# A change to a kernel

A Trainium2 kernel in Tile for eight cores. Each change is traced through the code before it is run; then its result is given, and at the end why.

## The inputs

From the reference program:

~~~python
kernel_name = 'mk_prb_d1_jaxref_r8_0d6f52'
_drawn_inputs = setup_float32
def setup_float32(seed: int=0):
    np.random.seed(seed)
    _w = jnp.asarray
    def _L0_attn_setup():
        import jax, jax.numpy as jnp
        import numpy as np
        DIM_IN, DIM_K, DIM_V, N_QUERY = (128, 128, 128, 8)
        def _kaiming_uniform(key, shape):
            fan_in = shape[-2] if len(shape) > 1 else shape[-1]
            gain = 1.0 / np.sqrt(3.0)
            bound = gain * np.sqrt(3.0 / fan_in)
            return jax.random.uniform(key, shape, jnp.float32, -bound, bound)
        key = jax.random.key(0)
        kx, kq, kk, kv, ko = jax.random.split(key, 5)
        x = jax.random.normal(kx, (4, 256, DIM_IN), dtype=jnp.float32)
        proj_q = _kaiming_uniform(kq, (N_QUERY, DIM_IN, DIM_K))
        proj_k = _kaiming_uniform(kk, (DIM_IN, DIM_K))
        proj_v = _kaiming_uniform(kv, (DIM_IN, DIM_V))
        proj_o = _kaiming_uniform(ko, (N_QUERY, DIM_IN, DIM_V))
        return {'x': x, 'proj_q': proj_q, 'proj_k': proj_k, 'proj_v': proj_v, 'proj_o': proj_o}
    _L0_attn_in = _L0_attn_setup()
    def _L0_ffn_setup():
        import jax, jax.numpy as jnp
        import numpy as np
        A, M, H = (4, 128, 128)
        E, N = (8, 512)
        key = jax.random.key(0)
        kx, k1, k2 = jax.random.split(key, 3)
        x = jax.random.normal(kx, (A, M, H), dtype=jnp.float32)
        w1 = jax.random.normal(k1, (E, H, N), dtype=jnp.float32) * 0.02
        w2 = jax.random.normal(k2, (E, N, H), dtype=jnp.float32) * 0.02
        return {'x': x, 'w1': w1, 'w2': w2}
    _L0_ffn_in = _L0_ffn_setup()
    _d = {'L0_attn_x': _L0_attn_in['x'], 'L0_attn_proj_q': _L0_attn_in['proj_q'], 'L0_attn_proj_k': _L0_attn_in['proj_k'], 'L0_attn_proj_v': _L0_attn_in['proj_v'], 'L0_attn_proj_o': _L0_attn_in['proj_o'], 'L0_ffn_w1': _L0_ffn_in['w1'], 'L0_ffn_w2': _L0_ffn_in['w2']}
    _x0 = _d['L0_attn_x']
    _d['L0_attn_x'] = jax.random.normal(jax.random.fold_in(jax.random.key(0), 1), (8, 1024, 128), dtype=_x0.dtype)
    del _x0
    return _d
def setup_float32(seed=0):
    import zlib
    import numpy as np
    out = dict(_drawn_inputs(seed))
    spreads = {}
    factors = {}
    for name, (base, spread) in spreads.items():
        noise = np.random.default_rng([zlib.crc32(name.encode()), seed]).standard_normal(out[name].shape)
        drawn = base * np.exp(spread * noise) if base else spread * noise
        out[name] = jnp.asarray(drawn.astype(out[name].dtype))
    for name, factor in factors.items():
        out[name] = (out[name] * factor).astype(out[name].dtype)
    return out
def setup_inputs():
    return {k: jnp.asarray(v).astype(jnp.bfloat16) for k, v in setup_float32(0).items()}
~~~

## The kernel

This version passes the check below.

~~~python
from contextlib import ExitStack
import concourse.bass as bass
from concourse import mybir
from concourse.libnrt import PhysicalAddress, get_dma_mask_from_physical, logical_to_physical_core_id
from concourse.masks import make_identity
BF = mybir.dt.bfloat16
F32 = mybir.dt.float32
ACT = mybir.ActivationFunctionType
ALU = mybir.AluOpType
ET = mybir.EngineType
CORES = ("core_a", "core_b", "hbm")
NH = 8
NB = 8
CB = 2
NC = NB // CB
CQ = CB * 128
SHIFT = 50.0
LIMIT = 110.0 ** 2
AX = mybir.AxisListType.X
GROUP = [list(range(8))]
def input_shard_spec():
    return {
        "L0_attn_x": (CORES, None, None),
        "L0_ffn_w1": (CORES, None, None),
        "L0_ffn_w2": (CORES, None, None),
    }
def kernel(tc, ins, outs):
    nc = tc.nc
    x = ins["L0_attn_x"][0].rearrange("(p j) d -> p j d", j=NB)
    wq, wk = ins["L0_attn_proj_q"], ins["L0_attn_proj_k"]
    wv, wo = ins["L0_attn_proj_v"], ins["L0_attn_proj_o"]
    w1, w2 = ins["L0_ffn_w1"][0], ins["L0_ffn_w2"][0]
    out = outs[0][:, :, :].rearrange("r (p j) d -> p r (j d)", j=NB)
    with ExitStack() as ctx:
        const = ctx.enter_context(tc.sbuf_pool(name="const", bufs=1))
        ptp = ctx.enter_context(tc.sbuf_pool(name="ptp", bufs=4))
        small = ctx.enter_context(tc.sbuf_pool(name="small", bufs=4))
        ring = ctx.enter_context(tc.psum_pool(name="ring", bufs=3))
        accp = ctx.enter_context(tc.psum_pool(name="accp", bufs=2))
        def ctile(shape, dt, name):
            return const.tile(shape, dt, name=name)
        xt = ctile([128, NB, 128], BF, "xt")
        wk_t = ctile([128, 128], BF, "wk_t")
        wv_t = ctile([128, 128], BF, "wv_t")
        wo_t = ctile([128, 4, 2, 128], BF, "wo_t")
        wq_t = ctile([128, NH, 128], BF, "wq_t")
        w1_t = ctile([128, 512], BF, "w1_t")
        w2_t = ctile([128, 4, 128], BF, "w2_t")
        wor = wo[:, :, :].rearrange("(a two) d v -> a (two d) v", two=2).rearrange("a (p e) v -> p a e v", e=2)
        wqr = wq[:, :, :].rearrange("h d k -> d h k")
        nc.sync.dma_start(out=xt[:, 0:4], in_=x[:, 0:4])
        nc.scalar.dma_start(out=xt[:, 4:8], in_=x[:, 4:8])
        nc.sync.dma_start(out=wo_t[:], in_=wor)
        nc.scalar.dma_start(out=wv_t[:], in_=wv[:, :])
        nc.scalar.preload_act_table_set("natural_log_exp_and_others")
        nc.sync.dma_start(out=wk_t[:], in_=wk[:, :])
        nc.sync.dma_start(out=wq_t[:, 0:4], in_=wqr[:, 0:4])
        nc.sync.dma_start(out=wq_t[:, 4:8], in_=wqr[:, 4:8])
        nc.sync.dma_start(out=w1_t[:], in_=w1[:, :])
        nc.sync.dma_start(out=w2_t[:], in_=w2[:, :].rearrange("(c n) h -> n c h", n=128))
        warm = ctile([128, 512], BF, "warm")
        nc.vector.memset(warm[:], 0.0)
        eps_t = ctile([128, 1], F32, "eps_t")
        nc.vector.memset(eps_t[:], 1e-5)
        ident = ctile([128, 128], BF, "ident")
        make_identity(nc, ident[:])
        va = ctile([128, NB, NH, 130], BF, "va")
        nc.gpsimd.memset(va[:, :, :, 128:129], 1.0)
        ones = ctile([128, 1], BF, "ones")
        nc.vector.memset(ones[:], 1.0)
        mean_w = ctile([128, 1], BF, "mean_w")
        nc.vector.memset(mean_w[:], 1.0 / 512)
        xn = ctile([128, NB, 128], BF, "xn")
        xnT = ctile([128, NB, 128], BF, "xnT")
        xnTf = xnT[:].rearrange("p j t -> p (j t)")
        kT = ctile([128, NB, 128], BF, "kT")
        qT = ctile([128, NH, 1024], BF, "qT")
        sq = ctile([128, NH, 1024], BF, "sq")
        sqk = ctile([128, 1024], BF, "sqk")
        alpha = ctile([128, 1], F32, "alpha")
        good = ctile([128, 1], mybir.dt.int32, "good")
        xbar = ctile([128, 1], BF, "xbar")
        nkbar = ctile([128, 1], F32, "nkbar")
        yacc = ctile([128, NB, 128], F32, "yacc")
        yout = ctile([128, NB, 128], BF, "yout")
        every = ctile([128, NC, 8, CQ], BF, "every")
        woT = ctile([128, 1152], BF, "woT")
        bw = ctile([128, NH, 128], BF, "bw")
        ge = ctile([128, 128], BF, "ge")
        gall = ctile([128, 8, 128], BF, "gall")
        g_t = ctile([128, 128], BF, "g_t")
        def slot(dt=F32):
            return ring.tile([128, 1024], dt, name="slot", tag="slot")
        def flat(ap):
            return ap.rearrange("p a b -> p (a b)")
        cc = ctx.enter_context(tc.collective(replica_groups=GROUP, shared_outs=[gall[:], every[:]], sems=1 + NC))
        ctx.enter_context(tc.manual_schedule(engines={ET.PE, ET.Activation, ET.DVE, ET.SP}))
        st = ctile([128, NB, 6], F32, "st")
        mv = ctile([128, NB, 2], F32, "mv")
        lnv = ctile([128, NB], F32, "lnv")
        rstd = ctile([128, NB], F32, "rstd")
        def stats(js):
            for j in js:
                nc.vector.bn_stats(st[:, j], xt[:, j])
        def aggr(js):
            for j in js:
                nc.vector.bn_aggr(mv[:, j], st[:, j])
            sl = slice(js[0], js[-1] + 1)
            nc.scalar.activation(lnv[:, sl], mv[:, sl, 1], ACT.Ln, bias=eps_t[:])
            nc.scalar.activation(rstd[:, sl], lnv[:, sl], ACT.Exp, scale=-0.5)
        def apply(js):
            for j in js:
                nc.vector.tensor_scalar(xn[:, j], xt[:, j], mv[:, j, 0:1], rstd[:, j:j + 1],
                                        ALU.subtract, ALU.mult)
        def transposes(u):
            xps[u] = slot(BF)
            for i in range(4):
                nc.tensor.transpose(xps[u][:, i * 128:(i + 1) * 128], xn[:, 4 * u + i], ident[:])
        def evac_transposes(u):
            nc.vector.tensor_copy(xnTf[:, u * 512:(u + 1) * 512], xps[u][:, 0:512])
        xps = {}
        def wo_transposes(u):
            ps = slot(BF)
            if u == 0:
                nc.tensor.transpose(ps[:, 0:128], wv_t[:], ident[:])
            for i in range(4):
                nc.tensor.transpose(ps[:, 128 + i * 128:256 + i * 128], wo_t[:, 2 * u + i // 2, i % 2], ident[:])
            if u == 0:
                nc.scalar.copy(woT[:, 0:640], ps[:, 0:640])
            else:
                nc.scalar.copy(woT[:, 640:1152], ps[:, 128:640])
        def bw_half(u):
            ps = slot()
            rhs = woT[:, 128 + u * 512:640 + u * 512].rearrange("v (a e p) -> v a p e", a=2, e=2)
            nc.tensor.matmul(ps[:, 0:512], woT[:, 0:128], rhs, start=True, stop=True)
            nc.scalar.copy(flat(bw[:, 4 * u:4 * u + 4]), ps[:, 0:512])
        ps = slot()
        for i in range(7):
            nc.tensor.matmul(ps[:, 0:512], warm[:, 0:128], warm[:], start=True, stop=True)
        stats(range(0, 4))
        aggr(range(0, 4))
        stats(range(4, 8))
        wo_transposes(0)
        apply(range(0, 4))
        bw_half(0)
        transposes(0)
        aggr(range(4, 8))
        evac_transposes(0)
        kps = accp.tile([128, 512], F32, name="acc", tag="acc")
        for j in range(4):
            nc.tensor.matmul(kps[:, 0:1], xn[:, j], mean_w[:], start=(j == 0), stop=(j == 3))
        nc.vector.tensor_copy(xbar[:], kps[:, 0:1])
        nc.tensor.matmul(kps[:, 1:2], wk_t[:], xbar[:], start=True, stop=True)
        nc.vector.tensor_scalar(nkbar[:], kps[:, 1:2], -1.0, None, ALU.mult)
        items = []
        def evac_to(eng, dst, src):
            if eng == "a":
                nc.scalar.copy(dst, src)
            else:
                nc.vector.tensor_copy(dst, src)
        def keys(u):
            ps = accp.tile([128, 512], F32, name="acc", tag="acc")
            nc.tensor.matmul(ps[:], wk_t[:], xnTf[:, u * 512:(u + 1) * 512], start=True, stop=True)
            nc.scalar.activation(flat(kT[:, 4 * u:4 * u + 4]), ps[:], ACT.Identity, bias=nkbar[:])
        def q_first(u, eng):
            ps = slot()
            for i in range(4):
                nc.tensor.matmul(ps[:, i * CQ:(i + 1) * CQ], wq_t[:, 4 * u + i], xnTf[:, 0:CQ], start=True, stop=True)
            evac_to(eng, qT[:, 4 * u:4 * u + 4, 0:CQ], ps[:].rearrange("p (h q) -> p h q", h=4))
        def q_item(h, eng):
            def fill(ps):
                nc.tensor.matmul(ps[:, 0:512], wq_t[:, h], xnTf[:, CQ:CQ + 512], start=True, stop=True)
                nc.tensor.matmul(ps[:, 512:768], wq_t[:, h], xnTf[:, CQ + 512:1024], start=True, stop=True)
            def evac(ps):
                evac_to(eng, qT[:, h, CQ:1024], ps[:, 0:768])
                nc.gpsimd.tensor_tensor(sq[:, h, CQ:1024], qT[:, h, CQ:1024], qT[:, h, CQ:1024], ALU.mult)
            items.append((fill, evac, None))
        def v_item(j, eng):
            def fill(ps):
                for u in range(2):
                    nc.tensor.matmul(ps[:, u * 512:(u + 1) * 512], xnT[:, j], flat(bw[:, 4 * u:4 * u + 4]),
                                     start=True, stop=True)
            def evac(ps):
                evac_to(eng, va[:, j, :, 0:128], ps[:].rearrange("p (h d) -> p h d", h=NH))
            items.append((fill, evac, None))
        def run(item):
            ps = slot()
            item[0](ps)
            item[1](ps)
        nm = ctile([128, 2], BF, "nm")
        nmax = ctile([128, 2, 2], F32, "nmax")
        def bound(step, blocks, ps):
            n = len(blocks)
            for i, b in enumerate(blocks):
                nc.tensor.matmul(ps[:, i:i + 1], b, ones[:], start=True, stop=True)
            nk = 8 if step == 0 else 0
            nc.vector.reduce_max(nm[:, 0:1], ps[:, nk:n], axis=AX)
            if nk:
                nc.vector.reduce_max(nm[:, 1:2], ps[:, 0:nk], axis=AX)
            for k in range(2 if nk else 1):
                nc.tensor.matmul(ps[:, 128 + k * 128:256 + k * 128], nm[:, k:k + 1].to_broadcast([128, 128]), ident[:],
                                 start=True, stop=True)
            m = 2 if nk else 1
            nc.vector.reduce_max(nmax[:, step, 0:m], ps[:, 128:128 + m * 128].rearrange("p (k t) -> p k t", k=m),
                                 axis=AX)
            nc.vector.tensor_scalar(alpha[:] if nk else good[:], nmax[:, step, 0:1], nmax[:, 0, 1:2], LIMIT,
                                    ALU.mult, ALU.is_le)
            if not nk:
                nc.vector.tensor_scalar(good[:], good[:], alpha[:], None, ALU.mult)
        def square(dst, src):
            nc.vector.tensor_tensor(dst, src, src, ALU.mult)
        accs = {}
        def s_item(h, c, s):
            state = {}
            def fill(ps):
                for i in range(4):
                    nc.tensor.matmul(ps[:, i * CQ:(i + 1) * CQ], kT[:, s * 4 + i], qT[:, h, c * CQ:(c + 1) * CQ],
                                     start=True, stop=True)
            def evac(ps):
                state["pt"] = pt = ptp.tile([128, 4, CQ], BF, name="pt", tag="pt")
                nc.scalar.activation(flat(pt[:]), ps[:], ACT.Exp, bias=-SHIFT, scale=alpha[:] if c == 0 else 1.0)
            def post():
                pt = state["pt"]
                if s == 0:
                    accs[h, c] = accp.tile([128, 512], F32, name="acc", tag="acc")
                acc = accs[h, c]
                for i in range(4):
                    kb = s * 4 + i
                    for qb in range(CB):
                        nc.tensor.matmul(acc[:, qb * 129:(qb + 1) * 129], pt[:, i, qb * 128:(qb + 1) * 128],
                                         va[:, kb, h, 0:129], start=(kb == 0 and qb == 0),
                                         stop=(kb == NB - 1 and qb == CB - 1), skip_group_check=True)
                if s == 1:
                    finish(h, c)
            items.append((fill, evac, post))
        def ffn_fill(ps):
            for j in range(NB):
                nc.tensor.matmul(ps[:, j * 128:(j + 1) * 128], xnT[:, j], g_t[:], start=True, stop=True)
        def ffn_item():
            def evac(ps):
                nc.vector.tensor_tensor(flat(yacc[:, 0:CB]), ps[:, 0:CQ], flat(yacc[:, 0:CB]), ALU.add)
                nc.vector.tensor_tensor(flat(yacc[:, CB:NB]), ps[:, CQ:1024], flat(xt[:, CB:NB]), ALU.add)
            items.append((ffn_fill, evac, None))
        def bound_item():
            def fill(ps):
                bound(1, [sq[:, h, q * 128:(q + 1) * 128] for h in range(NH) for q in range(CB, NB)], ps)
            items.append((fill, lambda ps: None, None))
        def slow_path():
            ps = slot()
            ffn_fill(ps)
            nc.vector.tensor_tensor(flat(yacc[:]), ps[:], flat(xt[:]), ALU.add)
            m = ctile([128, 1], F32, "slow_m")
            r = ctile([128, 1], F32, "slow_r")
            pb = ctile([128, NB, 128], BF, "slow_p")
            pT = ctile([128, NB, 128], BF, "slow_pT")
            for h in range(NH):
                for b in range(NB):
                    ps = slot()
                    for u in range(2):
                        nc.tensor.matmul(ps[:, u * 512:(u + 1) * 512], qT[:, h, b * 128:(b + 1) * 128],
                                         flat(kT[:, 4 * u:4 * u + 4]), start=True, stop=True)
                    nc.vector.reduce_max(m[:], ps[:], axis=AX, negate=True)
                    nc.scalar.activation(flat(pb[:]), ps[:], ACT.Exp, bias=m[:])
                    pp = slot(BF)
                    for kb in range(NB):
                        nc.tensor.transpose(pp[:, kb * 128:(kb + 1) * 128], pb[:, kb], ident[:])
                    nc.vector.tensor_copy(flat(pT[:]), pp[:])
                    acc = accp.tile([128, 512], F32, name="acc", tag="acc")
                    for kb in range(NB):
                        nc.tensor.matmul(acc[:, 0:129], pT[:, kb], va[:, kb, h, 0:129],
                                         start=(kb == 0), stop=(kb == NB - 1))
                    nc.vector.reciprocal(r[:], acc[:, 128:129])
                    nc.vector.scalar_tensor_tensor(yacc[:, b], acc[:, 0:128], r[:], yacc[:, b], ALU.mult, ALU.add)
            nc.vector.memset(kT[:], 0.0)
            nc.vector.memset(va[:, :, :, 0:128], 0.0)
        def finish(h, c):
            acc = accs.pop((h, c))
            rl = small.tile([128, CB], F32, name="rl", tag="rl")
            a = acc[:, 0:CB * 129].rearrange("p (j d) -> p j d", j=CB)
            nc.vector.reciprocal(rl[:], a[:, :, 128])
            for i in range(CB):
                b = c * CB + i
                prev = xt[:, b] if c == 0 and h == 0 else yacc[:, b]
                nc.vector.scalar_tensor_tensor(yout[:, b] if h == NH - 1 else yacc[:, b],
                                               a[:, i, 0:128], rl[:, i:i + 1], prev, ALU.mult, ALU.add)
            if h == NH - 1:
                gather(c)
        def ffn_weights():
            w1T = ctile([128, 4, 128], BF, "w1T")
            ps = slot(BF)
            for c in range(4):
                nc.tensor.transpose(ps[:, c * 128:(c + 1) * 128], w1_t[:, c * 128:(c + 1) * 128], ident[:])
            nc.vector.tensor_copy(flat(w1T[:]), ps[:, 0:512])
            def second():
                ps = slot()
                for c in range(4):
                    nc.tensor.matmul(ps[:, 0:128], w1T[:, c], w2_t[:, c], start=(c == 0), stop=(c == 3))
                nc.vector.tensor_copy(ge[:], ps[:, 0:128])
                inc = cc.remote_dma_broadcast_einops(gall[:], ge[:], remote_sem=cc.sems[0], repeat="R p f -> S p R f")
                cc.wait_inc(cc.sems[0], inc, acquire=[gall[:]])
                gs = ctile([128, 4, 128], F32, "gs")
                nc.gpsimd.tensor_tensor(gs[:], gall[:, 0:4], gall[:, 4:8], ALU.add)
                nc.gpsimd.tensor_tensor(gs[:, 0:2], gs[:, 0:2], gs[:, 2:4], ALU.add)
                nc.gpsimd.tensor_tensor(g_t[:], gs[:, 0], gs[:, 1], ALU.add)
            return second
        def gather(c):
            mine = flat(yout[:, c * CB:(c + 1) * CB])
            cols = slice(c * CQ, (c + 1) * CQ)
            nc.sync.dma_start(out=out[:, 0, cols], in_=mine)
            for arm in tc.SwitchCoreId([ET.Pool, ET.SP], n=256):
                rank = arm.logical % 8
                phys = [logical_to_physical_core_id(arm.logical - rank + r, arm.node_id_4) for r in range(8)]
                root = [p for p in range(128) if physical(p, arm.node_id_4) == arm.logical - rank][0]
                masks = {}
                for r in range(1, 8):
                    p = [p for p in range(128) if physical(p, arm.node_id_4) == arm.logical - rank + r][0]
                    masks[r] = get_dma_mask_from_physical(p, root)
                if rank == 0:
                    total = sum(bin(m).count("1") for m in masks.values())
                    cc.wait_inc(cc.sems[1 + c], total, acquire=[every[:, c]])
                    nc.sync.dma_start(out=out[:, 1:8, cols], in_=every[:, c, 1:8])
                else:
                    pa = PhysicalAddress.from_phys(root, node_id=arm.node_id_4)
                    cc.remote_dma(every[:, c, rank], mine, remote_sem=cc.sems[1 + c],
                                  pid=pa.pnc, routing_id=pa.rid, dma_engine_mask=masks[rank])
        def physical(p, node):
            from concourse.libnrt import physical_to_logical_core_id
            return physical_to_logical_core_id(p, node)
        keys(0)
        apply(range(4, 8))
        q_first(0, "a")
        wo_transposes(1)
        bw_half(1)
        v_item(0, "a")
        run(items.pop())
        q_first(1, "a")
        transposes(1)
        evac_transposes(1)
        square(sq[:, 0:4, 0:CQ], qT[:, 0:4, 0:CQ])
        keys(1)
        v_item(1, "v")
        run(items.pop())
        square(sq[:, 4:8, 0:CQ], qT[:, 4:8, 0:CQ])
        square(sqk[:], flat(kT[:]))
        v_item(2, "a")
        run(items.pop())
        bound(0, [sqk[:, i * 128:(i + 1) * 128] for i in range(8)]
              + [sq[:, h, q * 128:(q + 1) * 128] for h in range(NH) for q in range(CB)],
              accp.tile([128, 512], F32, name="acc", tag="acc"))
        s_item(0, 0, 0)
        v_item(3, "v")
        v_item(4, "a")
        s_item(1, 0, 0)
        v_item(5, "v")
        v_item(6, "a")
        s_item(0, 0, 1)
        v_item(7, "v")
        s_item(1, 0, 1)
        for h in range(2, NH):
            s_item(h, 0, 0)
            if h < 6:
                q_item(2 * h - 4, "v")
            s_item(h, 0, 1)
            if h < 6:
                q_item(2 * h - 3, "v")
            if h == 6:
                ffn_item()
                bound_item()
        check_at = len(items) - 1
        for c in range(1, NC):
            for h in range(NH):
                s_item(h, c, 0)
                s_item(h, c, 1)
        D = 2
        n = len(items)
        for i in range(n + D):
            if i < n:
                fill, evac, _ = items[i]
                ps = slot()
                fill(ps)
                evac(ps)
            if i == check_at:
                ok = nc.values_load(good[0:1, 0:1], engines=[ET.PE, ET.Activation, ET.DVE], min_val=0, max_val=1)
                with tc.If(ok == 0, preferred_fallthrough_block=False):
                    slow_path()
            if i >= D and items[i - D][2]:
                items[i - D][2]()
            if i == 10:
                second = ffn_weights()
            if i == 12:
                second()
~~~

## The check

Each version is built for the chip and then run in the instruction-level simulator with its race detector on. The run must end, and the outputs must be finite and agree with the reference within bounds. A version can fail by a data race, a semaphore race, a deadlock, NaN or inf, wrong values, a read of memory that it has not written, or a refusal by the build. The simulator fills memory that was never written with NaN and refuses most reads of bytes that still belong to an earlier tile. Tile gives a tile its slot at its first write; tiles of one tag take their slots in the order in which the code first writes them, while other ready work may be reordered; a deadlock over slots is found when the kernel is built.

## Change 1, to the kernel above

~~~diff
--- before.py
+++ after.py
@@ -77,7 +77,7 @@
         qT = ctile([128, NH, 1024], BF, "qT")
         sq = ctile([128, NH, 1024], BF, "sq")
         sqk = ctile([128, 1024], BF, "sqk")
-        alpha = ctile([128, 1], F32, "alpha")
+        safe = ctile([128, 4], F32, "safe")
         good = ctile([128, 1], mybir.dt.int32, "good")
         xbar = ctile([128, 1], BF, "xbar")
         nkbar = ctile([128, 1], F32, "nkbar")
@@ -119,6 +119,11 @@
         def evac_transposes(u):
             nc.vector.tensor_copy(xnTf[:, u * 512:(u + 1) * 512], xps[u][:, 0:512])
         xps = {}
+        def evac_to(eng, dst, src):
+            if eng == "a":
+                nc.scalar.copy(dst, src)
+            else:
+                nc.vector.tensor_copy(dst, src)
         def wo_transposes(u):
             ps = slot(BF)
             if u == 0:
@@ -128,12 +133,12 @@
             if u == 0:
                 nc.scalar.copy(woT[:, 0:640], ps[:, 0:640])
             else:
-                nc.scalar.copy(woT[:, 640:1152], ps[:, 128:640])
+                nc.vector.tensor_copy(woT[:, 640:1152], ps[:, 128:640])
         def bw_half(u):
             ps = slot()
             rhs = woT[:, 128 + u * 512:640 + u * 512].rearrange("v (a e p) -> v a p e", a=2, e=2)
             nc.tensor.matmul(ps[:, 0:512], woT[:, 0:128], rhs, start=True, stop=True)
-            nc.scalar.copy(flat(bw[:, 4 * u:4 * u + 4]), ps[:, 0:512])
+            evac_to("v" if u else "a", flat(bw[:, 4 * u:4 * u + 4]), ps[:, 0:512])
         ps = slot()
         for i in range(7):
             nc.tensor.matmul(ps[:, 0:512], warm[:, 0:128], warm[:], start=True, stop=True)
@@ -142,8 +147,8 @@
         stats(range(4, 8))
         wo_transposes(0)
         apply(range(0, 4))
+        transposes(0)
         bw_half(0)
-        transposes(0)
         aggr(range(4, 8))
         evac_transposes(0)
         kps = accp.tile([128, 512], F32, name="acc", tag="acc")
@@ -153,62 +158,57 @@
         nc.tensor.matmul(kps[:, 1:2], wk_t[:], xbar[:], start=True, stop=True)
         nc.vector.tensor_scalar(nkbar[:], kps[:, 1:2], -1.0, None, ALU.mult)
         items = []
-        def evac_to(eng, dst, src):
-            if eng == "a":
-                nc.scalar.copy(dst, src)
-            else:
-                nc.vector.tensor_copy(dst, src)
         def keys(u):
             ps = accp.tile([128, 512], F32, name="acc", tag="acc")
             nc.tensor.matmul(ps[:], wk_t[:], xnTf[:, u * 512:(u + 1) * 512], start=True, stop=True)
             nc.scalar.activation(flat(kT[:, 4 * u:4 * u + 4]), ps[:], ACT.Identity, bias=nkbar[:])
-        def q_first(u, eng):
-            ps = slot()
-            for i in range(4):
-                nc.tensor.matmul(ps[:, i * CQ:(i + 1) * CQ], wq_t[:, 4 * u + i], xnTf[:, 0:CQ], start=True, stop=True)
-            evac_to(eng, qT[:, 4 * u:4 * u + 4, 0:CQ], ps[:].rearrange("p (h q) -> p h q", h=4))
-        def q_item(h, eng):
+        def square(eng, dst, src):
+            eng.tensor_tensor(dst, src, src, ALU.mult)
+        def q_item(c, u, eng, sq_eng=None):
             def fill(ps):
-                nc.tensor.matmul(ps[:, 0:512], wq_t[:, h], xnTf[:, CQ:CQ + 512], start=True, stop=True)
-                nc.tensor.matmul(ps[:, 512:768], wq_t[:, h], xnTf[:, CQ + 512:1024], start=True, stop=True)
-            def evac(ps):
-                evac_to(eng, qT[:, h, CQ:1024], ps[:, 0:768])
-                nc.gpsimd.tensor_tensor(sq[:, h, CQ:1024], qT[:, h, CQ:1024], qT[:, h, CQ:1024], ALU.mult)
-            items.append((fill, evac, None))
-        def v_item(j, eng):
-            def fill(ps):
-                for u in range(2):
-                    nc.tensor.matmul(ps[:, u * 512:(u + 1) * 512], xnT[:, j], flat(bw[:, 4 * u:4 * u + 4]),
+                for i in range(4):
+                    nc.tensor.matmul(ps[:, i * CQ:(i + 1) * CQ], wq_t[:, 4 * u + i], xnTf[:, c * CQ:(c + 1) * CQ],
                                      start=True, stop=True)
             def evac(ps):
-                evac_to(eng, va[:, j, :, 0:128], ps[:].rearrange("p (h d) -> p h d", h=NH))
+                q = qT[:, 4 * u:4 * u + 4, c * CQ:(c + 1) * CQ]
+                evac_to(eng, q, ps[:].rearrange("p (h q) -> p h q", h=4))
+                if sq_eng:
+                    square(sq_eng, sq[:, 4 * u:4 * u + 4, c * CQ:(c + 1) * CQ], q)
+            items.append((fill, evac, None))
+        def v_item(t, u, eng):
+            def fill(ps):
+                for i in range(2):
+                    nc.tensor.matmul(ps[:, i * 512:(i + 1) * 512], xnT[:, 2 * t + i], flat(bw[:, 4 * u:4 * u + 4]),
+                                     start=True, stop=True)
+            def evac(ps):
+                evac_to(eng, va[:, 2 * t:2 * t + 2, 4 * u:4 * u + 4, 0:128],
+                        ps[:].rearrange("p (j h d) -> p j h d", j=2, h=4))
             items.append((fill, evac, None))
         def run(item):
             ps = slot()
             item[0](ps)
             item[1](ps)
-        nm = ctile([128, 2], BF, "nm")
-        nmax = ctile([128, 2, 2], F32, "nmax")
-        def bound(step, blocks, ps):
+        nm = ctile([128, 5], BF, "nm")
+        nmax = ctile([128, 5], F32, "nmax")
+        def norms(ps, col, blocks):
             n = len(blocks)
             for i, b in enumerate(blocks):
                 nc.tensor.matmul(ps[:, i:i + 1], b, ones[:], start=True, stop=True)
-            nk = 8 if step == 0 else 0
-            nc.vector.reduce_max(nm[:, 0:1], ps[:, nk:n], axis=AX)
-            if nk:
-                nc.vector.reduce_max(nm[:, 1:2], ps[:, 0:nk], axis=AX)
-            for k in range(2 if nk else 1):
-                nc.tensor.matmul(ps[:, 128 + k * 128:256 + k * 128], nm[:, k:k + 1].to_broadcast([128, 128]), ident[:],
+            nc.vector.reduce_max(nm[:, col:col + 1], ps[:, 0:n], axis=AX)
+        def decide(ps, cols):
+            n = len(cols)
+            for i, c in enumerate(cols):
+                nc.tensor.matmul(ps[:, 128 + i * 128:256 + i * 128], nm[:, c:c + 1].to_broadcast([128, 128]), ident[:],
                                  start=True, stop=True)
-            m = 2 if nk else 1
-            nc.vector.reduce_max(nmax[:, step, 0:m], ps[:, 128:128 + m * 128].rearrange("p (k t) -> p k t", k=m),
-                                 axis=AX)
-            nc.vector.tensor_scalar(alpha[:] if nk else good[:], nmax[:, step, 0:1], nmax[:, 0, 1:2], LIMIT,
-                                    ALU.mult, ALU.is_le)
-            if not nk:
-                nc.vector.tensor_scalar(good[:], good[:], alpha[:], None, ALU.mult)
-        def square(dst, src):
-            nc.vector.tensor_tensor(dst, src, src, ALU.mult)
+            nc.vector.reduce_max(nmax[:, cols[0]:cols[-1] + 1],
+                                 ps[:, 128:128 + n * 128].rearrange("p (k t) -> p k t", k=n), axis=AX)
+            k = cols[-1] - 1
+            nc.vector.tensor_scalar(safe[:, k:k + 1], nmax[:, k + 1:k + 2], nmax[:, 0:1], LIMIT, ALU.mult, ALU.is_le)
+        def q_squares(h0, h1, c):
+            return [sq[:, h, q * 128:(q + 1) * 128] for h in range(h0, h1) for q in range(c * CB, (c + 1) * CB)]
+        def bound_items(k, blocks):
+            items.append((lambda ps: norms(ps, k + 1, blocks), lambda ps: None, None))
+            items.append((lambda ps: decide(ps, [k + 1]), lambda ps: None, None))
         accs = {}
         def s_item(h, c, s):
             state = {}
@@ -218,7 +218,7 @@
                                      start=True, stop=True)
             def evac(ps):
                 state["pt"] = pt = ptp.tile([128, 4, CQ], BF, name="pt", tag="pt")
-                nc.scalar.activation(flat(pt[:]), ps[:], ACT.Exp, bias=-SHIFT, scale=alpha[:] if c == 0 else 1.0)
+                nc.scalar.activation(flat(pt[:]), ps[:], ACT.Exp, bias=-SHIFT, scale=safe[:, c + h // 4:c + h // 4 + 1] if c == 0 else (safe[:, 2:3] if c == 1 else 1.0))
             def post():
                 pt = state["pt"]
                 if s == 0:
@@ -241,10 +241,6 @@
                 nc.vector.tensor_tensor(flat(yacc[:, 0:CB]), ps[:, 0:CQ], flat(yacc[:, 0:CB]), ALU.add)
                 nc.vector.tensor_tensor(flat(yacc[:, CB:NB]), ps[:, CQ:1024], flat(xt[:, CB:NB]), ALU.add)
             items.append((ffn_fill, evac, None))
-        def bound_item():
-            def fill(ps):
-                bound(1, [sq[:, h, q * 128:(q + 1) * 128] for h in range(NH) for q in range(CB, NB)], ps)
-            items.append((fill, lambda ps: None, None))
         def slow_path():
             ps = slot()
             ffn_fill(ps)
@@ -253,11 +249,15 @@
             r = ctile([128, 1], F32, "slow_r")
             pb = ctile([128, NB, 128], BF, "slow_p")
             pT = ctile([128, NB, 128], BF, "slow_pT")
-            for h in range(NH):
+            vh = ctile([128, NB, 130], BF, "slow_v")
+            qh = ctile([128, 1024], BF, "slow_q")
+            with tc.For_i(0, NH) as h:
+                nc.vector.tensor_copy(vh[:], va[:, :, bass.ds(h, 1), :].rearrange("p k o d -> p k (o d)"))
+                nc.vector.tensor_copy(qh[:], qT[:, bass.ds(h, 1), :].rearrange("p o q -> p (o q)"))
                 for b in range(NB):
                     ps = slot()
                     for u in range(2):
-                        nc.tensor.matmul(ps[:, u * 512:(u + 1) * 512], qT[:, h, b * 128:(b + 1) * 128],
+                        nc.tensor.matmul(ps[:, u * 512:(u + 1) * 512], qh[:, b * 128:(b + 1) * 128],
                                          flat(kT[:, 4 * u:4 * u + 4]), start=True, stop=True)
                     nc.vector.reduce_max(m[:], ps[:], axis=AX, negate=True)
                     nc.scalar.activation(flat(pb[:]), ps[:], ACT.Exp, bias=m[:])
@@ -267,10 +267,11 @@
                     nc.vector.tensor_copy(flat(pT[:]), pp[:])
                     acc = accp.tile([128, 512], F32, name="acc", tag="acc")
                     for kb in range(NB):
-                        nc.tensor.matmul(acc[:, 0:129], pT[:, kb], va[:, kb, h, 0:129],
+                        nc.tensor.matmul(acc[:, 0:129], pT[:, kb], vh[:, kb, 0:129],
                                          start=(kb == 0), stop=(kb == NB - 1))
                     nc.vector.reciprocal(r[:], acc[:, 128:129])
                     nc.vector.scalar_tensor_tensor(yacc[:, b], acc[:, 0:128], r[:], yacc[:, b], ALU.mult, ALU.add)
+            nc.vector.tensor_copy(yout[:, 0:CB], yacc[:, 0:CB])
             nc.vector.memset(kT[:], 0.0)
             nc.vector.memset(va[:, :, :, 0:128], 0.0)
         def finish(h, c):
@@ -283,7 +284,9 @@
                 prev = xt[:, b] if c == 0 and h == 0 else yacc[:, b]
                 nc.vector.scalar_tensor_tensor(yout[:, b] if h == NH - 1 else yacc[:, b],
                                                a[:, i, 0:128], rl[:, i:i + 1], prev, ALU.mult, ALU.add)
-            if h == NH - 1:
+            if h == NH - 1 and c > 0:
+                if c == 1:
+                    gather(0)
                 gather(c)
         def ffn_weights():
             w1T = ctile([128, 4, 128], BF, "w1T")
@@ -328,46 +331,64 @@
             return physical_to_logical_core_id(p, node)
         keys(0)
         apply(range(4, 8))
-        q_first(0, "a")
-        wo_transposes(1)
-        bw_half(1)
-        v_item(0, "a")
+        q_item(0, 0, "a")
         run(items.pop())
-        q_first(1, "a")
+        v_item(0, 0, "a")
+        first_v = items.pop()
+        vps = slot()
+        first_v[0](vps)
         transposes(1)
         evac_transposes(1)
-        square(sq[:, 0:4, 0:CQ], qT[:, 0:4, 0:CQ])
         keys(1)
-        v_item(1, "v")
+        square(nc.vector, sq[:, 0:4, 0:CQ], qT[:, 0:4, 0:CQ])
+        square(nc.vector, sqk[:], flat(kT[:]))
+        first_v[1](vps)
+        v_item(1, 0, "a")
         run(items.pop())
-        square(sq[:, 4:8, 0:CQ], qT[:, 4:8, 0:CQ])
-        square(sqk[:], flat(kT[:]))
-        v_item(2, "a")
-        run(items.pop())
-        bound(0, [sqk[:, i * 128:(i + 1) * 128] for i in range(8)]
-              + [sq[:, h, q * 128:(q + 1) * 128] for h in range(NH) for q in range(CB)],
-              accp.tile([128, 512], F32, name="acc", tag="acc"))
+        bps = accp.tile([128, 512], F32, name="acc", tag="acc")
+        norms(bps, 1, q_squares(0, 4, 0))
+        norms(bps, 0, [sqk[:, i * 128:(i + 1) * 128] for i in range(8)])
+        wo_transposes(1)
+        decide(bps, [0, 1])
+        bw_half(1)
         s_item(0, 0, 0)
-        v_item(3, "v")
-        v_item(4, "a")
+        v_item(2, 0, "v")
+        v_item(3, 0, "v")
+        s_item(0, 0, 1)
+        q_item(0, 1, "a", nc.vector)
         s_item(1, 0, 0)
-        v_item(5, "v")
-        v_item(6, "a")
-        s_item(0, 0, 1)
-        v_item(7, "v")
         s_item(1, 0, 1)
-        for h in range(2, NH):
-            s_item(h, 0, 0)
-            if h < 6:
-                q_item(2 * h - 4, "v")
-            s_item(h, 0, 1)
-            if h < 6:
-                q_item(2 * h - 3, "v")
+        v_item(0, 1, "v")
+        s_item(2, 0, 0)
+        v_item(1, 1, "a")
+        s_item(2, 0, 1)
+        bound_items(1, q_squares(4, 8, 0))
+        v_item(2, 1, "v")
+        s_item(3, 0, 0)
+        v_item(3, 1, "v")
+        s_item(3, 0, 1)
+        s_item(4, 0, 0)
+        q_item(1, 0, "v", nc.gpsimd)
+        s_item(4, 0, 1)
+        s_item(5, 0, 0)
+        q_item(1, 1, "v", nc.gpsimd)
+        s_item(5, 0, 1)
+        s_item(6, 0, 0)
+        s_item(6, 0, 1)
+        s_item(7, 0, 0)
+        bound_items(2, q_squares(0, 8, 1))
+        s_item(7, 0, 1)
+        for h in range(NH):
+            s_item(h, 1, 0)
+            if h < 4:
+                q_item(2 + h // 2, h % 2, "v", nc.gpsimd)
+            if h == 4:
+                ffn_item()
+            s_item(h, 1, 1)
             if h == 6:
-                ffn_item()
-                bound_item()
+                bound_items(3, q_squares(0, 8, 2) + q_squares(0, 8, 3))
         check_at = len(items) - 1
-        for c in range(1, NC):
+        for c in range(2, NC):
             for h in range(NH):
                 s_item(h, c, 0)
                 s_item(h, c, 1)
@@ -380,7 +401,9 @@
                 fill(ps)
                 evac(ps)
             if i == check_at:
-                ok = nc.values_load(good[0:1, 0:1], engines=[ET.PE, ET.Activation, ET.DVE], min_val=0, max_val=1)
+                nc.vector.tensor_reduce(safe[:, 3:4], safe[:], axis=AX, op=ALU.min)
+                nc.vector.tensor_copy(good[:], safe[:, 3:4])
+                ok = nc.values_load(good[0:1, 0:1], min_val=0, max_val=1)
                 with tc.If(ok == 0, preferred_fallthrough_block=False):
                     slow_path()
             if i >= D and items[i - D][2]:
~~~

### Trace

1. The diff in order.
- `alpha` becomes `safe` [128,4] F32.
- `evac_to` moves up. `woT[:, 640:1152]` and the second `bw` half are evacuated on DVE.
- `transposes(0)` now precedes `bw_half(0)`, both in ring tag `slot`.
- `q_item(c, u, eng, sq_eng)` and `v_item(t, u, eng)` take over from per-head and per-block items.
- `nm`/`nmax` grow to 5 columns. `norms`, `decide` and `bound_items` replace `bound`.
- The Exp scale is chosen from `safe` by chunk and head.
- `slow_path` gets a `For_i`, `slow_v`, `slow_q` and a copy into `yout`.
- `gather(0)` moves to the end of chunk 1.
- The item order is rewritten: `ffn_item()` goes inside the chunk-1 loop, and `check_at` falls after chunk 1.
- `values_load` loses its engine list, and a min-reduce of `safe` precedes it.

2. Columns of `safe`. `decide(bps, [0, 1])` has `k = cols[-1] - 1` = 0, so it writes column 0 from `nmax` 1 and 0. `bound_items(1, ...)` calls `norms` with column 2, then `decide` with [2], giving k=1. `bound_items(2)` gives k=2 from `nm` column 3, and `bound_items(3)` gives k=3 from column 4. Both 5-wide tiles hold them. Readers: chunk 0 uses `h // 4`, so column 0 for heads 0 to 3 and column 1 for heads 4 to 7. Column 1 is written after `s_item(2, 0, 1)`, before `s_item(4, 0, 0)`. Column 2 is written before `s_item(7, 0, 1)`, hence before chunk 1. All four columns are written before the min-reduce. Nothing is read early here.

3. Sources for the norms. `q_squares(0, 4, 0)` reads `sq` heads 0 to 3, written by `square(nc.vector, sq[:, 0:4, 0:CQ], ...)`. Heads 4 to 7 come from `q_item(0, 1, "a", nc.vector)`, queued before `bound_items(1`. Chunk 1 comes from `q_item(1, 0)` and `q_item(1, 1)`, before `bound_items(2`. Chunks 2 and 3 come from `q_item(2 + h // 2, h % 2)`: h=0 gives (2,0), h=1 (2,1), h=2 (3,0), h=3 (3,1), all before h=6. The GpSimd squares use SBUF operands only, as the Trainium skill's PSUM page requires of GpSimd.

4. PSUM in `norms`/`decide`. In `bps` each norms call writes columns 0:8, and `decide` writes 128:384; the tile is 512 wide. Could `start=True` spoil earlier columns? The Trainium skill's PSUM page says `first_mm` clears bits and not data, and each matmul here is a complete group. The 32-block case writes columns 0:32 of a fresh slot. Sound.

5. Ring slots, three of them. Opening order: warm, wo(0), xps[0], bw(0). The fourth needs the warm slot, whose matmuls have no reader and end on PE. DVE reaches `apply(range(0, 4))` without needing bw(0), so PE's `transposes(0)` can run and bw(0) follows. Later `vps` is held while `transposes(1)` takes and frees another slot; `keys(1)` uses `accp`. At most two ring slots stay live there. No cycle is seen.

6. Values of `va`. `v_item(t, u)` multiplies `xnT[:, 2t+i]` by four heads of `bw`; 2 × 512 F32 fills two banks. The destination `va[:, 2t:2t+2, 4u:4u+4, 0:128]` has three free dims matching `p j h d`. Item indices: s(0,0,0) is 0, v(2,0) 1, v(3,0) 2, s(0,0,1) 3. The post of index 3 runs at i=5, after blocks 4 to 7 were evacuated. Head 4 is index 17 or later, and v(3,1) is index 15. Good for every head.

7. `yacc` and the moved `ffn_item()`. Question: who writes `yacc[:, 2:8]` before chunk 1's first finish? The choice of `prev` in `finish` is unchanged: `prev = xt[:, b] if c == 0 and h == 0 else yacc[:, b]`. The writers of `yacc` are `finish`, `ffn_item` and `slow_path`. In `ffn_item`, `nc.vector.tensor_tensor(flat(yacc[:, CB:NB]), ps[:, CQ:1024], flat(xt[:, CB:NB]), ALU.add)` initialises blocks 2 to 7. Before the change this was queued at h=6 of chunk 0, so its evacuation preceded `finish(0, 1)`.

8. Run the new order. Chunk 0 finishes write `yacc[:, 0:2]` only (b = 0, 1). The chunk-1 loop at h=0 appends s(0,1,0), q(2,0), s(0,1,1); h=1 appends s(1,1,0), q(2,1), s(1,1,1); and so on. `if h == 4: ffn_item()` comes after s(4,1,0). The post of s(0,1,1) runs two items after it, when q(2,1) is issued, and calls `finish(0, 1)`. There b = 2, 3, c=1, so `prev` is `yacc[:, 2]` and then `yacc[:, 3]`. Many items still stand before the FFN evacuation.

9. Could another order rescue it? `tc.manual_schedule(engines={ET.PE, ET.Activation, ET.DVE, ET.SP})` covers DVE, and both `finish` and the FFN evacuation are DVE instructions in that code order. `slow_path` also writes all of `yacc`, but only at `check_at`, after chunk 1, and only if `ok == 0`. `yacc` lies in the bufs=1 pool `const`, and no memset of it is printed. So `scalar_tensor_tensor` reads 128 F32 columns per block that nothing has written, which the simulator holds as NaN.

10. Consequences if the run went on. Heads 0 to 3 of chunk 1, or at least those finished by then, leave NaN in `yacc[:, 2:4]`, and the FFN evacuation then overwrites those blocks with `ps + xt`, discarding the heads. Separately, `finish(7, 0)` writes `yout[:, 0:2]` from `yacc` before the FFN term is added to `yacc[:, 0:CB]`, and only `slow_path` copies `yacc` to `yout` again. Chunk 0 would thus be sent without its FFN term. Both are finite wrong values, met later.

11. Remaining places. `gather(0)` after `finish(7, 1)` reads `yout[:, 0:2]`, written earlier, and its semaphore stays `cc.sems[1]`. `tensor_reduce(safe[:, 3:4], safe[:], ...)` writes a column it reads, one output after four inputs. New SBUF tiles are about 4 KiB, which is small. Whether a `For_i` inside the `If` under manual scheduling is accepted is not in the printed lines; the Trainium skill does not say.

12. Weighing. The certain fault is the first one in step 8: `finish(0, 1)` reads `yacc[:, 2]` before any write, on every schedule. Wrong values from the missing FFN term and lost heads come after it. The unwritten read precedes the NaN it yields, so the forecast is a failure by a read of never-written memory, with NaN on the way as the alternative name for the same event.

Verdict before the run: it reads memory that it has not written, or goes out of bounds (chance of passing: 3 in 100).

### Result

The version read memory that it had not written, or went out of bounds.

~~~text
concourse.bass_interp.WorkerFailure: Worker process crashed during simulation: 1 (exit code 1), 4 (exit code 1), 5 (exit code 1), 6 (exit code 1), 7 (exit code 1), 8 (exit code 1)
Worker 1 raised RuntimeError: Attempt to read data for sbuf tensor yacc_151 (id: 29) accessed memory that's uninitialized
(The other workers' errors are in this exception's `raised`, and on stderr.)
~~~

## Trying a fix

Steps 7 to 10 found it: `yacc_151` in the message is `yacc`, read by `finish(0, 1)` before the moved `ffn_item()` fills it. The same slip: `slow_v` copies column 129 of `va`, never written. A repair must also restore chunk 0's FFN term.

~~~diff
--- before.py
+++ after.py
@@ -66,5 +66,5 @@
         make_identity(nc, ident[:])
         va = ctile([128, NB, NH, 130], BF, "va")
-        nc.gpsimd.memset(va[:, :, :, 128:129], 1.0)
+        nc.gpsimd.memset(va[:, :, :, 128:130], 1.0)
         ones = ctile([128, 1], BF, "ones")
         nc.vector.memset(ones[:], 1.0)
@@ -239,6 +239,7 @@
         def ffn_item():
             def evac(ps):
-                nc.vector.tensor_tensor(flat(yacc[:, 0:CB]), ps[:, 0:CQ], flat(yacc[:, 0:CB]), ALU.add)
-                nc.vector.tensor_tensor(flat(yacc[:, CB:NB]), ps[:, CQ:1024], flat(xt[:, CB:NB]), ALU.add)
+                nc.vector.tensor_tensor(flat(yout[:, 0:CB]), ps[:, 0:CQ], flat(yacc[:, 0:CB]), ALU.add)
+                nc.vector.tensor_tensor(flat(yacc[:, CB:2 * CB]), ps[:, CQ:2 * CQ], flat(yacc[:, CB:2 * CB]), ALU.add)
+                nc.vector.tensor_tensor(flat(yacc[:, 2 * CB:NB]), ps[:, 2 * CQ:1024], flat(xt[:, 2 * CB:NB]), ALU.add)
             items.append((ffn_fill, evac, None))
         def slow_path():
@@ -282,6 +283,6 @@
             for i in range(CB):
                 b = c * CB + i
-                prev = xt[:, b] if c == 0 and h == 0 else yacc[:, b]
-                nc.vector.scalar_tensor_tensor(yout[:, b] if h == NH - 1 else yacc[:, b],
+                prev = xt[:, b] if c < 2 and h == 0 else yacc[:, b]
+                nc.vector.scalar_tensor_tensor(yout[:, b] if h == NH - 1 and c > 0 else yacc[:, b],
                                                a[:, i, 0:128], rl[:, i:i + 1], prev, ALU.mult, ALU.add)
             if h == NH - 1 and c > 0:
~~~

Chunks 0 and 1 now start from `xt`. The FFN evacuation adds to both, puts chunk 0 into `yout` after `finish(7, 0)`, and initialises blocks 4 to 7 before chunk 2. `gather(0)` reads the finished blocks. No tile or slot is added. The remaining risk is a second fault that the early stop hid, such as the in-place minimum over `safe`, the looped slow path or the two gathers issued together; the arithmetic itself is complete, so passing is likely. Chance of passing: 84 in 100.

The patched version passed the check.

The pass confirms the order of initialisation and the values that the run compared. The printed result does not show that `slow_path` ran, so the `va` hunk is not proven; the patched version was not run on a chip. The patch cures the fault and keeps the FFN item in chunk 1, at the price of one more DVE add. Queueing `ffn_item()` in chunk 0 again would also mend it, but gives up that move.

## Why change 1 failed

A block must be initialised before it is accumulated into, and its last term must be in the copy that is sent. Both rules come from the code. In the earlier kernel the FFN item stood at h == 6 of chunk 0, ahead of the finishes that depended on it.

A chip would be harmed (not run): by the code, blocks 2 and 3 lose heads 0 to 2, and `yout[:, 0:2]` lacks its FFN term.

The trace in hindsight. Step 8 decided it.

Step 10 leaves open how many heads of chunk 1 are lost. Counting items from 0, s_item(3, 1, 1) is item 40, so its post runs at i = 42, after the evacuation of the FFN item, which is item 42. Heads 0 to 2 are lost.

Steps 10 and 12 place the missing FFN term of chunk 0 after the unwritten read, which is wrong for its origin. s_item(7, 0, 1) is item 28, so finish(7, 0) forms `yout[:, 0:2]` at i = 30, before finish(0, 1) at i = 33. Only the sending of chunk 0, after finish(7, 1), comes later. In the patched version finish(7, 0) leaves its sum in `yacc`, and the FFN evacuation at i = 42 forms `yout[:, 0:2]`.

The doubt in step 11 over `For_i` inside `If` is settled for the build, since the failing version reached simulation.

To carry over. When a work item moves in a software-pipelined list, check whether it also initialises an accumulator, and compare its index with the delayed post that first reads each block of that accumulator and with the one that forms the copy to be sent. Comparing with the send alone is not enough: in the failing version the FFN evacuation at i = 42 came before `gather(0)`, but after finish(7, 0) had formed `yout[:, 0:2]`.
